# A change to a kernel

A Trainium2 kernel in raw Bass. Each change is traced through the code before it is run; then its result is given, and at the end why.

## The kernel

This version passes the check below. Parts that the changes do not touch are left out, as marked.

~~~python
import numpy as np
import concourse.bass as bass
from concourse import mybir
from contextlib import ExitStack
F32, F16, I32 = mybir.dt.float32, mybir.dt.float16, mybir.dt.int32
ALU = mybir.AluOpType
ACT = mybir.ActivationFunctionType
AX = mybir.AxisListType
P = 128
NODES, EDGES = 3125, 103125
BLOCKS = -(-NODES // P)
NPAD = BLOCKS * P
WIN = 20
RWIN = 19
TILES = -(-EDGES // P)
# ... lines 16 to 22 stand in the diff
F16_TOP = 60000.0
SCALE = 16.0
PAIR_SCALE0 = 1024.0
PAIR_TOP = 30000.0
EPS = 1e-5
PAIRS = EDGE_TILES // GT // 2
SLOT_TILES = 7
SLOTS = SLOT_TILES * P
CAP = 32
SPARE_AT, LAST_AT = 24 * CAP, 25 * CAP
PIECES = 3
SPARE_PAD = 1
ACROSS = 20
FIVE = 5
LANES = FIVE * 25
FIVES = -(-PAIRS // FIVE)
SPREAD = [(q, q * ACROSS, min(PAIRS, (q + 1) * ACROSS)) for q in range(-(-PAIRS // ACROSS))]
TAIL_AT = 4630
KEY_AT = 400
class Tally:
    def __init__(self, sem):
        self.sem, self.n, self.loop = sem, 0, None
    def inc(self, ins):
        ins.then_inc(self.sem, 1)
        self.n += 1
        return ins
    def enter(self, i, per):
        self.loop = (i, per, self.n)
    def leave(self, iterations):
        i, per, n0 = self.loop
        assert self.n - n0 == per, (self.n - n0, per)
        self.n, self.loop = n0 + per * iterations, None
    def now(self):
        return self.n if self.loop is None else self.loop[0] * self.loop[1] + self.n
    def link(self, eng, ins):
        self.inc(ins)
        eng.wait_ge(self.sem, self.now())
        return ins
class Prog:
    def __init__(self, nc, ctx, dram):
# ... lines 63 to 66 left out
        self.h16 = sb("h16", [P, BLOCKS, 2, HID], F16)
        self.work = sb("work", [P, 4 * 5 * HID], F32)
        self.wts = sb("wts", [P, 2, HID], F32)
        self.rows = sb("rows", [P, 3, HID], F32)
        self.ident = sb("ident", [P, P], F32)
        self.cols = sb("cols", [P, 4, BLOCKS], F32)
# ... lines 73 to 75 left out
        self.csig = sb("csig", [P, BLOCKS], F32)
        self.psum = ctx.enter_context(nc.psum_tensor("psum", [P, 8, 512], F32))
        self.n_sem, self.live = 0, []
        self.at = 0
    def sem(self, name):
# ... lines 81 to 86 stand in the diff
        self.nc.all_engine_barrier()
        self.live = []
    def carve(self, start=None):
        if start is not None:
            self.at = start
        whole = self.arena[:, :].bitcast(F32)
        def piece(words, dt=F32, parts=P):
            a = whole[0:parts, self.at:self.at + words]
            self.at += words
            assert self.at <= BLOCKS * NPAD // 2, self.at
            return a if dt == F32 else a.bitcast(dt)
        return piece
class Bodies:
    def __init__(self):
        self.of = {}
    def sync(self, f):
        self.of["sync"] = f
    def gpsimd(self, f):
        self.of["gpsimd"] = f
    def scalar(self, f):
        self.of["scalar"] = f
    def vector(self, f):
        self.of["vector"] = f
    def tensor(self, f):
        self.of["tensor"] = f
def run(p, fast, general=None):
    def body(name):
        def both(e):
# ... lines 115 to 119 left out
            asked = e.value_load(p.flag[0:1, 0:1], min_val=0, max_val=1)
# ... lines 121 to 128 left out
        at = dict(sync=block.sync, gpsimd=block.gpsimd, scalar=block.scalar, vector=block.vector, tensor=block.tensor)
# ... lines 130 to 133 left out
class Serial:
    def __init__(self, p, steps, iterations):
        self.steps, self.iterations = steps, iterations
        self.done, self.dma, self.passed = p.sem("steps"), p.sem("gathered"), p.sem("passed")
    def body(self, e, me):
# ... lines 139 to 154 left out
def held(eng, sem, value, passed):
    eng.wait_ge(sem, value)
    eng.sem_inc(passed)
def bcast(ap, parts, at, n):
    return ap.rearrange("p (n o) -> p n o", o=1).to_broadcast([parts, n, at])
def prepare(p, t):
    nc, d = p.nc, p.d
    s_ld, s_io, s_ps = p.sem("loaded"), p.sem("iota"), p.sem("summed")
    s_sq = p.sem("sqrt")
    block = Bodies()
# ... lines 165 to 176 left out
    def _(e):
        big = dict(allow_small_or_imprecise_dtypes=True)
        e.iota(t.iota_f, [[1, REL * WIN]], base=0, channel_multiplier=0, **big).then_inc(s_io, 1)
        e.iota(t.iota_h, [[1, SLOTS]], base=0, channel_multiplier=0, **big).then_inc(s_io, 1)
        e.memset(p.ident[:, :], 0.0).then_inc(s_io, 1)
        e.wait_ge(s_io, 3)
        e.affine_select(out=p.ident[:, :], in_=p.ident[:, :], compare_op=ALU.not_equal, fill=1.0,
                        base=0, pattern=[[-1, P]], channel_multiplier=1).then_inc(s_io, 1)
# ... lines 185 to 206 left out
        groups = TILES // GT + 1
# ... lines 208 to 230 left out
    def _(e):
        e.wait_ge(s_ld, 13 * 16)
        e.wait_ge(s_sq, 1)
        e.activation(t.sig[:, 0:3], t.sig[:, 0:3], ACT.Exp, scale=-1.0).then_inc(s_sq, 1)
    @block.tensor
    def _(e):
        e.wait_ge(s_sq, 1)
        e.matmul(p.psum[0:1, 0, 0:8], t.ones[:, 0:1], t.bad[:, :], start=True, stop=True).then_inc(s_ps, 1)
# ... lines 239 to 247 left out
    def _(e):
        big = dict(allow_small_or_imprecise_dtypes=True)
        e.iota(t.gen_iota, [[1, GW]], base=0, channel_multiplier=0, **big).then_inc(s_go, 1)
        e.iota(t.gen_starts, [[GW, NW]], base=0, channel_multiplier=0, **big).then_inc(s_go, 1)
def count_relations_general(p, t):
    s_go = p.sem("constants")
    block = Bodies()
# ... lines 255 to 259 left out
        at = t.cnt[:, k * GW:(k + 1) * GW]
# ... lines 261 to 264 left out
    s_z = p.sem("zeroed")
    @block.vector
    def _(e):
        e.wait_ge(s_go, 2)
        e.memset(t.cnt, 0.0).then_inc(s_z, 1)
        e.wait_ge(s_z, 1)
        loop.body(e, "vector")
    @block.tensor
    def _(e):
        loop.body(e, "tensor")
    return block
def edge_weights_general(p, t):
    nc, d = p.nc, p.d
    s_dg, s_sq, s_st = p.sem("degrees"), p.sem("root"), p.sem("stored")
    block = Bodies()
# ... lines 280 to 294 left out
    def _(e):
        store_weights(e, p, t, s_dg, s_st)
    @block.vector
    def _(e):
        v = Tally(p.sem("tail"))
        loop.body(e, "vector")
        finish_weights(e, v, p, t, s_dg, s_sq)
    @block.scalar
    def _(e):
        root_of_degree(e, t, s_dg, s_sq)
    @block.tensor
    def _(e):
        sum_degrees(e, p, t, s_dg)
        loop.body(e, "tensor")
# ... lines 309 to 317 left out
def finish_degrees(e, v, p, t, s_dg, s_sq):
    e.wait_ge(s_dg, 1)
    v.link(e, e.tensor_scalar(t.deg, p.psum[:, 7, 0:BLOCKS], 1.0, None, ALU.add))
    e.sem_inc(s_dg)
    e.wait_ge(s_sq, 1)
    inverse_root(v, e, t.degr, t.deg, t.degt)
    for k, f in ((1, SCALE), (3, 1 / SCALE)):
        v.inc(e.tensor_scalar(p.cols[:, k, :], t.degr, f, None, ALU.mult))
    e.wait_ge(v.sem, v.n)
def root_of_degree(e, t, s_dg, s_sq):
    e.wait_ge(s_dg, 2)
    e.activation(t.degr, t.deg, ACT.Sqrt).then_inc(s_sq, 1)
def sum_degrees(e, p, t, s_dg):
    for b in range(BLOCKS):
# ... lines 332 to 439 stand in the diff
    v.link(e, e.tensor_tensor(tmp, out, out, ALU.mult))
    v.link(e, e.tensor_tensor(tmp, tmp, value, ALU.mult))
    v.link(e, e.tensor_scalar(tmp, tmp, -0.5, 1.5, ALU.mult, ALU.add))
    v.link(e, e.tensor_tensor(out, out, tmp, ALU.mult))
def moments(v, e, x, stats, mv, n, passed):
    for k in range(n):
        v.inc(e.bn_stats(stats[:, k, :], x[:, k, :]))
    held(e, v.sem, v.now(), passed)
# ... lines 448 to 467 stand in the diff
        e.wait_ge(s_v, 1)
        e.dma_start(t.x[0:NODES - whole, BLOCKS - 1, :], d["x"][whole:NODES, :]).then_inc(s_ld, 16)
        e.wait_ge(s_sq, 3)
        e.dma_start(d["x_pad"].rearrange("(b p) f -> p b f", p=P), t.x).then_inc(s_st, 16)
        e.dma_start(d["h16_0"].rearrange("(b p) h f -> p b (h f)", p=P),
                    t.h0[:, :, :, :].rearrange("p b h f -> p b (h f)")).then_inc(s_st, 16)
        e.wait_ge(s_st, 32)
    @block.vector
    def _(e):
# ... lines 477 to 479 left out
        moments(v, e, t.x, t.stats, t.mv, BLOCKS, p.sem("passed"))
        v.link(e, e.tensor_scalar(t.var, t.mv[:, :, 1], EPS, None, ALU.add))
        e.sem_inc(s_sq)
        e.wait_ge(s_sq, 2)
# ... lines 484 to 488 left out
        e.wait_ge(s_v, v.n)
        v.link(e, e.tensor_scalar(t.h0[:, :, 0, :], t.y, 0.0, None, ALU.max))
        v.link(e, e.scalar_tensor_tensor(t.h0[:, :, 1, :], t.y, 0.0, t.h0[:, :, 0, :], ALU.max, ALU.subtract))
        e.sem_inc(s_sq)
    @block.scalar
    def _(e):
# ... lines 495 to 501 stand in the diff
    t.y = c(BLOCKS * RF).rearrange("p (b f) -> p b f", b=BLOCKS)
    t.h0 = c(BLOCKS * RF, F16).rearrange("p (b h f) -> p b h f", b=BLOCKS, h=2)
    t.stats = c(BLOCKS * 6).rearrange("p (b s) -> p b s", b=BLOCKS)
# ... lines 505 to 510 stand in the diff
def adjacency_memory(p, t):
    h = p.h16[:, :, :, :].rearrange("p a b c -> p (a b c)").bitcast(F32)
    w = p.work[:, :]
    n = AT * BLOCKS * WIN // 2
    m = AT * P // 2
    t.slof, t.keyf = h[:, 0:TPAD], h[:, TPAD:2 * TPAD]
    at = 2 * TPAD
# ... lines 518 to 522 left out
    t.gbase = w[:, 0:GPAD].bitcast(I32)
# ... lines 524 to 526 left out
    rest = GPAD + n + 2 * m
    t.away = w[:, rest:rest + ASCAL * P // 2].bitcast(F16).rearrange("p (k n) -> p k n", k=ASCAL)
    rest += ASCAL * P // 2
    c = BLOCKS * WIN // 2
    t.counts = [h[:, at + k * c:at + (k + 1) * c] for k in range(2)] + [
        w[:, rest + k * c:rest + (k + 1) * c] for k in range(2)]
# ... lines 533 to 535 left out
    t.oh_s = [a.bitcast(F16).rearrange("p (k n) -> p k n", k=AT) for a in t.oh_s]
    t.counts = [a.bitcast(F16) for a in t.counts]
def build_adjacency(p, t):
    G = AT // GT
    ROUNDS = EDGE_TILES // AT
# ... lines 541 to 548 stand in the diff
    passed = p.sem("passed")
    block = Bodies()
    @block.sync
    def _(e):
        e.sem_inc(s_put, 16)
        with e.Fori(0, ROUNDS) as i:
            e.wait_ge(s_cv, i + 2)
            e.dma_start(d["pull"][bass.ds(i, 1)].rearrange("g p n -> p (g n)"), t.put).then_inc(s_put, 16)
        e.wait_ge(s_sk, ROUNDS + 2)
        e.dma_start(d["slot_keys"][:, :], t.keys_of_slots).then_inc(s_out, 16)
        e.wait_ge(s_put, 16 * ROUNDS + 16)
# ... lines 560 to 571 stand in the diff
        e.wait_ge(s_ad, v.n)
        n0 = v.n
        regs = [e.alloc_register(f"adj_base{k}") for k in range(2 * G)]
        e.sem_inc(s_st)
        e.sem_inc(s_cv)
        e.sem_inc(s_sk, 2)
        def keys(r, par):
            e.wait_ge(s_key, r * NKEY + 1)
            e.wait_ge(s_src, r + 1)
            e.tensor_copy(t.stage[:, par, :, :], t.columns[:, :, bass.ds(r * AT, AT)]).then_inc(s_st, 1)
            e.wait_ge(s_st, r + 2)
            e.wait_ge(s_mm, r * G + 1)
            for k in range(AT):
                e.tensor_scalar(t.oh_k[par][:, k, :], t.iota_h[:, 0:WIDE], t.stage[:, par, 1, k:k + 1], None,
                                ALU.is_equal).then_inc(s_key, 1)
# ... lines 587 to 606 left out
        def adds(r, par, before):
            for g in range(G):
                base = e.snap(regs[par * G + g], min_val=0, max_val=NODES - 1)
                e.wait_ge(s_ct, r * G + g + 2 * G + 1)
                at = adj[:, :, bass.ds(base, WIN)]
                e.tensor_tensor(at, t.counts[par * G + g].rearrange("p (b w) -> p b w", b=BLOCKS), at, ALU.add).then_inc(s_ad, 1)
                e.wait_ge(s_ad, before + g + 1)
# ... lines 614 to 639 left out
    def _(e):
        e.sem_inc(s_ct, 2 * G)
        e.sem_inc(s_src, 2)
        def sources(r, par):
# ... lines 644 to 691 left out
        def place(r, par):
            e.wait_ge(s_slot, r * GT + GT)
            e.wait_ge(s_sk, r + 1)
            for c0, c1, bank in ((0, 512, 4 + 2 * par), (512, SLOTS, 5 + 2 * par)):
                for k in range(GT):
                    m = e.matmul(p.psum[:, bank, 0:c1 - c0], t.oh_s[par][:, GT + k, :], t.oh_slot[k][:, c0:c1],
                                 start=(k == 0), stop=(k == GT - 1))
            m.then_inc(s_gm, 1)
# ... lines 700 to 722 left out
GB = 5
GROUPS = BLOCKS // GB
GN = GB * P
def general_gcn_memory(p):
    t = Bag()
    edges = edge_columns(p)
# ... lines 729 to 733 left out
    t.pick, t.halves, t.row = c(1, I32), c(HID, F16), c(HID)
# ... lines 735 to 762 left out
    block = Bodies()
    for name in layers[0].of:
        def body(e, name=name):
            for layer in layers:
                layer.of[name](e)
        block.of[name] = body
    return block
def gcn_layer(p, l, fast, before):
# ... lines 771 to 773 left out
    KH = fin // P
# ... lines 775 to 777 left out
    work = p.work[:, :]
# ... lines 779 to 787 left out
    stats = ln[:, 0:6 * GB].rearrange("p (b s) -> p b s", b=GB)
    mv = ln[:, 30:40].rearrange("p (b s) -> p b s", b=GB)
    var, rstd, tmp, cs, ds = ln[:, 40:45], ln[:, 45:50], ln[:, 50:55], ln[:, 55:60], ln[:, 60:65]
    spare = ln[:, 65:66]
    csig = p.csig[:, :]
    bank = p.psum[:, :, :].rearrange("p a b -> p (a b)")
    s_w, s_tb, s_pr, s_wm, s_v, s_a, s_vq, s_st, s_x = (p.sem(n) for n in (
        "weights", "tables", "products", "weighted", "node_ops", "scalar_ops", "asked", "stored", "x"))
    s_hi, s_z = p.sem("high_halves"), p.sem("sums_out")
    s_next = [] if last else [p.sem("next_inputs") for _ in range(GROUPS - 1)]
    s_in = (before.inputs if before else [p.sem("inputs") for _ in range(GROUPS - 1)]) + [p.sem("last_input")]
    passed = p.sem("passed")
    NA = 1 if last else 3
    PARTS = (0, 2), (2, GB)
# ... lines 802 to 807 left out
        loop, s_go = general_aggregate(p, t, l, KH), p.sem("constants")
    block = Bodies()
# ... lines 810 to 1053 left out
    t.root, t.bias = c(RF), c(1)
# ... lines 1055 to 1064 left out
    parts, done = [], None
    for stage in range(4):
        part, done = relation_setup(p, t) if stage == 0 else relation_layer_general(p, t, stage - 1, done)
        parts.append(part)
    block = Bodies()
    for name in parts[0].of:
        def body(e, name=name):
            for part in parts:
                part.of[name](e)
        block.of[name] = body
# ... lines 1075 to 1079 left out
    block = Bodies()
# ... lines 1081 to 1093 left out
    def _(e):
        big = dict(allow_small_or_imprecise_dtypes=True)
        e.iota(t.iota, [[1, REL]], base=0, channel_multiplier=0, **big).then_inc(s_io, 1)
        e.iota(t.gen_iota, [[1, GW]], base=0, channel_multiplier=0, **big).then_inc(s_io, 1)
        e.iota(t.gen_starts, [[GW, NW]], base=0, channel_multiplier=0, **big).then_inc(s_io, 1)
    @block.vector
    def _(e):
        e.wait_ge(s_ld, 4 * 16)
        e.tensor_copy(t.gen_types, t.rels).then_inc(s_ev, 1)
        e.tensor_copy(t.gen_to, t.dsti).then_inc(s_ev, 1)
        for g in range(7):
            n = min(4, BLOCKS - 4 * g)
            e.wait_ge(s_tr, g + 1)
            e.tensor_copy(t.ht[:, g * 512:g * 512 + n * P], p.psum[:, g, 0:n * P]).then_inc(s_ev, 1)
    @block.tensor
    def _(e):
        e.wait_ge(s_r, 16)
        for b in range(BLOCKS):
            m = e.transpose(p.psum[:, b // 4, (b % 4) * P:(b % 4 + 1) * P], t.hrows[:, b, :], p.ident[:, :])
            if b % 4 == 3 or b == BLOCKS - 1:
                m.then_inc(s_tr, 1)
# ... lines 1115 to 1137 left out
        at = t.acc[:, k * GW:(k + 1) * GW]
# ... lines 1139 to 1142 left out
def relation_layer_general(p, t, l, before):
# ... lines 1144 to 1148 left out
    block = Bodies()
# ... lines 1150 to 1159 left out
        to = d["out"] if last else d[f"rows_{l + 1}"]
        parts = [(g, 4 * g, min(BLOCKS, 4 * g + 4)) for g in range(7)]
        whole = BLOCKS - 1 if last else BLOCKS
# ... lines 1163 to 1172 left out
    def _(e):
        e.wait_ge(before, 1)
        loop.body(e, "gpsimd")
    @block.vector
    def _(e):
# ... lines 1178 to 1189 left out
        for g in range(7):
            n = min(4, BLOCKS - 4 * g)
            e.wait_ge(s_fr, g + 2)
            part = p.psum[:, g, 0:n * P].rearrange("p (b f) -> p b f", b=n)
# ... lines 1194 to 1216 left out
def slot_memory(p, t):
# ... lines 1218 to 1220 left out
    at = TAIL_AT + n
    half = SLOTS // 2
    w = p.work[:, :]
    free = t.work_used
# ... lines 1225 to 1227 left out
    keys = (PAIRS * SLOT_TILES + 1) // 2
# ... lines 1229 to 1235 left out
def rank_memory(p, t):
# ... lines 1237 to 1240 left out
    t.place, t.base, t.over, t.tmp = (c(PAIRS * GT) for _ in range(4))
    t.code, t.bits, t.first = (c(PAIRS * GT, I32) for _ in range(3))
    t.start, t.piece = c(PAIRS * GT), c(PAIRS * GT)
    t.lower, t.every, t.none, t.raised = (c(P // 2, F16) for _ in range(4))
    def lanes(words, dt=F32):
# ... lines 1246 to 1255 left out
    t.wrong, t.wrong16, t.high = lanes(2), lanes(1, F16)[:, 0:1], lanes(1)
    t.blocks_i = c(PIECES * FIVES, I32)[0:FIVE]
    return t
def slots(p, t):
    nc, d = p.nc, p.d
# ... lines 1261 to 1267 stand in the diff
    def grid(a):
        return a.rearrange("p (g k) -> p g k", k=GT)
    def flat(a):
        return a.rearrange("p g b -> p (g b)")
    counted = p.psum[0:LANES, 6, 0:FIVES]
    before = p.psum[0:LANES, 6, 32:32 + FIVES]
# ... lines 1274 to 1277 left out
    def _(e):
        e.sem_inc(s_asked)
        e.wait_ge(s_bk, 1)
        e.dma_start(d["spare"][0:1, SPARE_PAD:].rearrange("o (c j s) -> (o j) c s", j=FIVE, s=PIECES),
                    t.blocks_i.rearrange("p (c s) -> p c s", s=PIECES)).then_inc(s_st, 16)
        e.wait_ge(s_st, 16)
    @block.gpsimd
    def _(e):
        ones = ((t.lower, 1.0), (t.every, 1.0), (t.none, 0.0), (t.raised, 512.0), (t.below, 1.0), (t.until, 1.0), (t.member, 1.0))
        for tile, value in ones:
            e.memset(tile, value).then_inc(s_io, 1)
# ... lines 1289 to 1297 left out
        e.wait_ge(s_io, 11)
        for tile in (t.below, t.until):
            v = tile.rearrange("p (j b) -> p j b", b=BLOCKS)
            e.affine_select(out=v, in_=v, compare_op=ALU.is_ge, fill=0.0, base=0, pattern=[[-BLOCKS, FIVE], [0, BLOCKS]],
# ... lines 1302 to 1307 stand in the diff
        iota = t.iota_f[:, 0:BLOCKS].rearrange("p (o b) -> p o b", o=1).to_broadcast([P, PAIRS, BLOCKS])
        for k in range(GT):
            e.tensor_tensor(t.ohb[:, k], bcast(odd(t.shif)[:, :, k], P, BLOCKS, PAIRS), iota, ALU.is_equal).then_inc(s_oh, 1)
        v.inc(e.tensor_copy(t.ident16, p.ident[0:LANES, 0:LANES]))
        v.inc(e.tensor_scalar(grid(t.base), odd(t.shif), BLOCKS - 1.5, float(CAP), ALU.is_gt, ALU.mult))
# ... lines 1313 to 1315 left out
        e.wait_ge(s_ct, 1)
# ... lines 1317 to 1326 left out
        for q, g0, g1 in SPREAD:
# ... lines 1328 to 1343 left out
        for q, g0, g1 in SPREAD:
# ... lines 1345 to 1377 left out
    def _(e):
# ... lines 1379 to 1381 left out
        for c in range(FIVES):
            g0, g1 = c * FIVE, min(PAIRS, (c + 1) * FIVE)
# ... lines 1384 to 1388 left out
        for to, tri in ((before, t.below), (upto, t.until)):
# ... lines 1390 to 1392 left out
        at = 0
        for q, g0, g1 in SPREAD:
# ... lines 1395 to 1397 left out
            for k in range(GT):
                if at >= 6:
                    e.wait_ge(s_used, at - 5)
                to = p.psum[:, at % 6, 0:n]
# ... lines 1402 to 1412 left out
NG = EDGE_TILES // GT
KEYS = REL * RWIN
BATCH = 8
HALF = BATCH // 2
TURN = 2 * BATCH
TP = TURN // 2
TURNS = NG // TURN
REST = NG - TURNS * TURN
RP = REST // 2
NB = 2 * TURNS + 2
G_AHEAD = 4
CHUNKS = [(c, 4 * c, min(BLOCKS, 4 * c + 4)) for c in range(7)]
TURN_BANK = (0, 1, 3, 4, 5)
# ... lines 1426 to 1429 left out
PARTS = HALF
# ... lines 1431 to 1435 left out
    t.rows = c(NPAD).rearrange("p (b f) -> p b f", b=BLOCKS)
    t.ht, t.acc = c(NPAD), c(NPAD)
    t.wr = c(REL * RF).rearrange("p (r o) -> p r o", r=REL)
    t.root, t.bias = c(RF), c(1)
# ... lines 1440 to 1442 left out
    t.pick, t.keys, t.skeys = c(TP * GT, I32), c(TP * GT), c(TP * SLOT_TILES)
    t.gbase = c(GPAD, I32)
# ... lines 1445 to 1454 left out
    t.winv = [p.work[:, q * KEYS * BATCH:(q + 1) * KEYS * BATCH].rearrange("p (g n) -> p g n", g=BATCH) for q in range(2)]
    return t
def relations(p, t):
    d = p.d
    s_ix, s_ky, s_io, s_r0, s_p0, s_x1, s_on, s_tb, s_sb = (p.sem(n) for n in (
        "sources", "keys", "iota", "rows", "pairs", "x1", "ones", "slot_keys", "spare"))
    s_w = p.sem("weights")
    s_wi = [p.sem(f"inverses{k}") for k in range(TP)]
    s_got = [p.sem(f"gathered{k}") for k in range(TP)]
    s_pl = [p.sem(f"pulled{k}") for k in range(G_AHEAD)]
    s_pk, s_oh, s_mm, s_ev, s_ot, s_ad = (p.sem(n) for n in ("picked", "onehots", "sums", "means", "outputs", "added"))
    s_ga, s_gv = p.sem("slots_filled"), p.sem("slots_taken")
    s_tr, s_ht, s_hi, s_lo, s_so = (p.sem(n) for n in ("turned", "columns", "high", "rows_ready", "stored"))
    s_rt, s_rv, s_ab, s_bd, s_sc = (p.sem(n) for n in ("root", "root_added", "absolute", "bounds", "scales"))
    passed = p.sem("passed")
    block = Bodies()
# ... lines 1471 to 1475 left out
    def _(e):
        e.dma_start(t.skey, d["slot_keys"][:, :]).then_inc(s_tb, 16)
        e.dma_start(t.idx, d["src_pt"][:, 0:EDGE_TILES]).then_inc(s_ix, 16)
        e.dma_start(t.key, d["key_pt"][:, 0:EDGE_TILES]).then_inc(s_ky, 16)
        e.dma_start(t.rows, d["rows_0"].rearrange("(b p) f -> p b f", p=P)).then_inc(s_r0, 16)
        e.dma_start(t.pairs, d["pair_0"].rearrange("(b p) h f -> p b (h f)", p=P)).then_inc(s_p0, 16)
        e.dma_start(t.gbase, d["gbase"].partition_broadcast(P)).then_inc(s_ky, 16)
        e.dma_start(t.spare[0:1, SPARE_PAD:], d["spare"][:, SPARE_PAD:SPARE_PAD + PIECES * PAIRS]).then_inc(s_sb, 16)
        def weights(l):
# ... lines 1485 to 1499 stand in the diff
        e.dma_start(t.rows, d["x1"].rearrange("(b p) f -> p b f", p=P)).then_inc(s_x1, 16)
# ... lines 1501 to 1522 stand in the diff
                e.wait_ge(s_ot, l * NB + NB)
                weights(l + 1)
            to = d["out"] if last else d[f"pair_{l + 1}"]
            for c, b0, b1 in CHUNKS:
                e.wait_ge(s_lo, 7 * l + c + 1)
# ... lines 1528 to 1530 left out
                elif b1 < BLOCKS:
                    e.dma_start(to[b0 * P:b1 * P, :].rearrange("(b p) f -> p b f", p=P),
                                t.rows[:, b0:b1, :]).then_inc(s_so, 16)
                else:
                    e.dma_start(to[b0 * P:NODES, :], t.rows[0:NODES - b0 * P, b0, :]).then_inc(s_so, 16)
# ... lines 1536 to 1564 left out
    def _(e):
        regs = [e.alloc_register(f"spare{k}") for k in range(TP * PIECES)]
        e.sem_inc(s_mm, MM0)
        e.wait_ge(s_r0, 16)
        for c, b0, b1 in CHUNKS:
            bank = TURN_BANK[c % 5]
# ... lines 1571 to 1575 left out
        def root(l):
# ... lines 1577 to 1592 left out
        for l in range(3):
            last = l == 2
            def quad(turn, j, c):
                at = turn * TP + (l * PAIRS + j)
                slot = j % G_AHEAD
# ... lines 1598 to 1779 left out
    def _(e):
        v = Tally(p.sem("scaling"))
        regs = [e.alloc_register(f"out_base{k}") for k in range(BATCH)]
# ... lines 1783 to 1790 left out
        def onehots(j):
            for k in range(GT):
                e.tensor_scalar(t.oh[:, j % 2, k, :], t.iota[:, 0:KEYS], t.keys[:, j * GT + k:j * GT + k + 1], None,
                                ALU.is_equal).then_inc(s_oh, 1)
            for c in range(SLOT_TILES):
                at = j * SLOT_TILES + c
                e.tensor_scalar(t.soh[:, j % 2, c, :], t.iota[:, 0:KEYS], t.skeys[:, at:at + 1], None,
                                ALU.is_equal).then_inc(s_oh, 1)
        def mean(l, turn, k):
            h = k // BATCH
            e.wait_ge(s_mm, turn * TURN + (MM0 + l * NG + k + 1))
# ... lines 1802 to 1813 stand in the diff
                    e.wait_ge(s_mm, turn * TURN + (MM0 + l * NG + 2 * j))
                    onehots((j + 1) % TP)
                mean(l, turn, 2 * j)
                if h and j % HALF == HALF - 1:
                    adds(l, turn, h - 1, BATCH)
                mean(l, turn, 2 * j + 1)
        def adds(l, turn, h, groups):
            first = turn * TURN + (l * NG + h * BATCH)
            where = turn * TURN + h * BATCH
            e.load(regs[0:groups], t.gbase[0:1, bass.ds(where, groups)])
            for k in range(groups):
                base = e.snap(regs[k], min_val=0, max_val=NODES - 1)
                to = t.acc[:, bass.ds(base, RWIN)]
# ... lines 1827 to 1841 left out
        for l in range(3):
# ... lines 1843 to 1859 left out
            for c, b0, b1 in CHUNKS:
                part = p.psum[:, TURN_BANK[c % 5], 0:(b1 - b0) * P].rearrange("p (b f) -> p b f", f=RF)
                e.wait_ge(s_tr, 7 * (l + 1) + c + 1)
                if last:
                    e.tensor_tensor(t.rows[:, b0:b1, :], part, t.rows[:, b0:b1, :], ALU.add).then_inc(s_lo, 1)
                else:
                    e.wait_ge(s_hi, 7 * l + c + 1)
                    e.scalar_tensor_tensor(t.pairs[:, b0:b1, RF:], part, t.scale[:, l + 1:l + 2], t.pairs[:, b0:b1, 0:RF],
                                           ALU.mult, ALU.subtract).then_inc(s_lo, 1)
            if not last:
                e.wait_ge(s_pk, PICKS * (l + 1) + 3)
                onehots(0)
    return block
# ... lines 1873 to 1888 stand in the diff
    outside(p, t)
    slot_memory(p, t)
    c = p.carve(0)
    t.typf, t.dstf, t.shif, t.dloc, t.wgt = (c(TPAD) for _ in range(5))
    t.src, t.dst, t.typ, t.shi, t.slo = (c(TPAD, I32) for _ in range(5))
    t.gbf, t.gdiff = c(GPAD), c(GPAD)
# ... lines 1895 to 1916 stand in the diff
        make(f"h16_{l}", (NPAD, 2, RF if l == 0 else HID), F16)
    for l in range(3):
        make(f"rows_{l}", (NPAD, RF), F32)
        make(f"pair_{l}", (NPAD, 2, RF), F16)
# ... lines 1921 to 1923 left out
def build(nc, dram):
    with ExitStack() as ctx:
        p = Prog(nc, ctx, dram)
        scratch(nc, dram)
        t = edge_columns(p)
# ... lines 1929 to 1936 stand in the diff
_F32 = ["x", "g0", "g1", "g2", "beta0", "beta1", "beta2", "b0", "b1", "b2", "b3", "a0", "a1", "a2",
        "W0", "W1", "W2", "W3"]
def kernel(**inputs):
    import concourse.bacc as bacc
# ... lines 1941 to 1949 left out
    spread = np.arange(TPAD * P, dtype=np.int32) * P % NODES
    src, dst, typ = tiles(inputs["src"], spread), tiles(inputs["dst"], -1), tiles(inputs["edge_type_16"], 0)
    for name, a in (("src", src), ("dst", dst), ("typ", typ)):
        given[name + "_pt"] = np.ascontiguousarray(a.reshape(TPAD, P).T)
    gbase = dst[::GT * P].copy()
# ... lines 1955 to 1963 left out
~~~

## The check

Each version is built for the chip and then run in the instruction-level simulator with its race detector on. The run must end, and the outputs must be finite and agree with the reference within bounds. A version can fail by a data race, a semaphore race, a deadlock, NaN or inf, wrong values, a read of memory that it has not written, or a refusal by the build. The simulator fills memory that was never written with NaN and refuses most reads of bytes that still belong to an earlier tile. The race detector takes semaphore waits and drains, with what follows from them, as order. Queue order serves between TensorE's matmuls and transposes, except in the row-tile case below; on another engine it does not order a compute instruction's write after an earlier compute instruction's read, whatever the distance. It also counts as data races, when nothing orders them, two engines on one PSUM bank and 32-partition quadrant, reads included; two matmuls from different row tiles of one tiling mode into one bank and quadrant; and two Pool instructions in which different Q7 cores both read or both write the same 16 partitions, the cores being counted from each operand's start partition. A wait on an engine's compute instruction covers its earlier compute instructions. Most reads of SBUF or PSUM bytes last written under another tensor's name are refused, padding included.

## Change 1, to the kernel above

~~~diff
--- before.py
+++ after.py
@@ -16,7 +16,6 @@
 GT = 4
 TPAD = 816
 GPAD = TPAD // GT
-CHUNK = 48
 EDGE_TILES = 808
 LAST = EDGES - (TILES - 1) * P
 IN_F, HID, REL, RF = 128, 256, 16, 128
@@ -81,6 +80,10 @@
         self.n_sem += 1
         handle = self.nc.alloc_semaphore(f"{name}_{self.n_sem}")
         self.live.append(handle)
+        return handle
+    def lasting(self, name):
+        handle = self.sem(name)
+        self.live.remove(handle)
         return handle
     def end_stage(self):
         self.nc.clear_and_free_semaphores(self.live)
@@ -332,108 +335,88 @@
         m = e.matmul(p.psum[:, 7, b:b + 1], t.cnt[:, b * P:(b + 1) * P], t.ones[0:32, 0:1], start=True, stop=True)
     m.then_inc(s_dg, 1)
 def count_relations(p, t):
-    nc = p.nc
-    G = CHUNK // GT
-    ROUNDS = TPAD // CHUNK
-    s_oh, s_cp, s_mm, s_ad = (p.sem(n) for n in ("onehots", "copied", "counted", "added"))
-    passed = p.sem("passed")
+    d = p.d
+    G = 4
+    NG = EDGE_TILES // GT
+    ROUNDS = -(-NG // G)
+    HALF_AT = 25
+    PER_BANK = 6
+    WIDE = G * RWIN
+    LOAD = 12
+    PARTS = (0, HALF_AT * GT), (HALF_AT * GT, ROUNDS * GT)
+    whole = (BLOCKS - 1) * P
+    s_16, s_hot, s_rest, s_mm, s_ad, s_tail, s_x = (p.sem(n) for n in (
+        "halves", "hot", "rest", "counted", "added", "tail", "x"))
     block = Bodies()
+    def spread(a):
+        return a.rearrange("p (g m k) -> p m g k", g=G, k=GT)
+    def edges(a):
+        return a.rearrange("p (m g k) -> p m g k", g=G, k=GT)
+    def place(m):
+        return m % (8 * PER_BANK) // PER_BANK, m % PER_BANK * WIDE
+    @block.sync
+    def _(e):
+        e.dma_start(t.x[:, 0:BLOCKS - 1, :], d["x"][0:whole, :].rearrange("(b p) f -> p b f", p=P)).then_inc(s_x, 16)
+        e.wait_ge(s_tail, 1)
+        e.dma_start(t.x[0:NODES - whole, BLOCKS - 1, :], d["x"][whole:NODES, :]).then_inc(s_x, 16)
+        e.wait_ge(s_x, 32)
+    @block.gpsimd
+    def _(e):
+        e.memset(t.x[:, BLOCKS - 1, :], 0.0).then_inc(s_tail, 1)
     @block.vector
     def _(e):
-        v = Tally(s_ad)
-        regs = [e.alloc_register(f"cnt_base{k}") for k in range(G)]
-        def onehots(r):
-            e.tensor_tensor(t.all_r[:, bass.ds(r * CHUNK * 32, CHUNK * 32)].rearrange("p (t r) -> p t r", r=32),
-                            t.iota_f[:, 0:32].rearrange("p (o r) -> p o r", o=1).to_broadcast([P, CHUNK, 32]),
-                            bcast(t.typf[:, bass.ds(r * CHUNK, CHUNK)], P, 32, CHUNK), ALU.is_equal).then_inc(s_oh, 1)
-            e.tensor_tensor(t.all_c[:, bass.ds(r * CHUNK * WIN, CHUNK * WIN)].rearrange("p (t w) -> p t w", w=WIN),
-                            t.iota_f[:, 0:WIN].rearrange("p (o r) -> p o r", o=1).to_broadcast([P, CHUNK, WIN]),
-                            bcast(t.dloc[:, bass.ds(r * CHUNK, CHUNK)], P, WIN, CHUNK), ALU.is_equal).then_inc(s_oh, 1)
-        def adds(r, par):
-            e.load(regs, t.gbase[0:1, bass.ds(r * G, G)])
-            e.wait_ge(s_mm, r + 3)
+        regs = [[e.alloc_register(f"cnt_base{q}_{k}") for k in range(LOAD)] for q in range(2)]
+        e.tensor_copy(spread(t.typ16), edges(t.typf)).then_inc(s_16, 1)
+        e.tensor_copy(spread(t.dloc16), edges(t.dloc)).then_inc(s_16, 1)
+        typ, dloc = (a.rearrange("p (g n) -> p g n", g=G) for a in (t.typ16, t.dloc16))
+        e.load(regs[0], t.gbase[0:1, 0:LOAD])
+        e.wait_ge(s_16, 2)
+        for a, z in PARTS:
+            for r in range(REL):
+                e.tensor_scalar(t.hot_r[:, :, r, a:z], typ[:, :, a:z], float(r), None, ALU.is_equal)
+            for w in range(RWIN):
+                one = e.tensor_scalar(t.hot_c[:, :, w, a:z], dloc[:, :, a:z], float(w), None, ALU.is_equal)
+            one.then_inc(s_hot, 1)
+        for n in range(NG):
+            if n % LOAD == 0 and n + LOAD < NG:
+                more = min(LOAD, NG - n - LOAD)
+                e.load(regs[n // LOAD % 2 ^ 1][0:more], t.gbase[0:1, n + LOAD:n + LOAD + more])
+            m, q = n // G, n % G
+            bank, at = place(m)
+            base = e.snap(regs[n // LOAD % 2][n % LOAD], min_val=0, max_val=NODES - 1)
+            to = t.quarters[32 * q:32 * q + REL, bass.ds(base, RWIN)]
+            if q == 0:
+                e.wait_ge(s_mm, m + 1)
+            if n >= G:
+                e.wait_ge(s_ad, n - G + 1)
+            e.tensor_tensor(to, to, p.psum[32 * q:32 * q + REL, bank, at + q * RWIN:at + (q + 1) * RWIN],
+                            ALU.add).then_inc(s_ad, 1)
+    @block.scalar
+    def _(e):
+        e.wait_ge(s_16, 1)
+        typ = t.typ16.rearrange("p (g o n) -> p g o n", g=G, o=1)
+        for a, z in PARTS:
             for g in range(G):
-                base = e.snap(regs[g], min_val=0, max_val=NODES - 1)
-                at = t.cnt[:, bass.ds(base, WIN)]
-                v.link(e, e.tensor_tensor(at, at, p.psum[0:32, par, g * WIN:(g + 1) * WIN], ALU.add))
-        onehots(0)
-        e.sem_inc(s_ad, 2 * G - 1)
-        v.n = 2 * G - 1
-        v.link(e, e.memset(t.cnt, 0.0))
-        with e.Fori(0, ROUNDS // 2) as i:
-            v.enter(i, 2 * G)
-            for par in range(2):
-                onehots(i * 2 + par + 1)
-                adds(i * 2 + par, par)
-            v.leave(ROUNDS // 2)
-        adds(ROUNDS - 1, 0)
-    @block.scalar
-    def _(e):
-        def copy(r, par):
-            held(e, s_oh, r * 2 + 2, passed)
-            held(e, s_mm, r + 1, passed)
-            e.activation(t.now_r[par], t.all_r[:, bass.ds(r * CHUNK * 32, CHUNK * 32)], ACT.Copy).then_inc(s_cp, 1)
-            e.activation(t.now_c[par], t.all_c[:, bass.ds(r * CHUNK * WIN, CHUNK * WIN)], ACT.Copy).then_inc(s_cp, 1)
-        with e.Fori(0, ROUNDS // 2) as i:
-            for par in range(2):
-                copy(i * 2 + par, par)
-        copy(ROUNDS - 1, 0)
+                e.activation(t.hot_r[:, g, REL:, a:z], typ[:, g, :, a:z].to_broadcast([P, 32 - REL, z - a]),
+                             ACT.Copy).then_inc(s_rest, 1)
     @block.tensor
     def _(e):
-        e.sem_inc(s_mm, 2)
-        def count(r, par):
-            e.wait_ge(s_cp, r * 2 + 2)
-            e.wait_ge(s_ad, r * G + G)
-            for k in range(CHUNK):
-                g = k // GT
-                m = e.matmul(p.psum[0:32, par, g * WIN:(g + 1) * WIN], t.now_r[par][:, k * 32:(k + 1) * 32],
-                             t.now_c[par][:, k * WIN:(k + 1) * WIN], start=(k % GT == 0), stop=(k % GT == GT - 1))
-            m.then_inc(s_mm, 1)
-        with e.Fori(0, ROUNDS // 2) as i:
-            for par in range(2):
-                count(i * 2 + par, par)
-        count(ROUNDS - 1, 0)
-    return block
-def window_weights(p, t):
-    nc, d = p.nc, p.d
-    NG = EDGE_TILES // GT
-    LOAD = 8
-    s_dg, s_sq, s_st, s_inv, s_key, s_win, s_seen = (p.sem(n) for n in (
-        "degrees", "root", "stored", "inverse", "keys", "windows", "copied"))
-    block = Bodies()
-    @block.sync
-    def _(e):
-        e.wait_ge(s_key, 1)
-        e.dma_start(d["key_pt"][:, :], t.wgt).then_inc(s_st, 16)
-        e.wait_ge(s_win, NG)
-        e.dma_start(d["winv"].rearrange("g r w -> r g w"), t.windows).then_inc(s_st, 16)
-        e.wait_ge(s_st, 32)
-    def copies(e, regs, first, copy):
-        for g0 in range(first, NG, 2 * LOAD):
-            n = min(LOAD, NG - g0)
-            e.load(regs[0:n], t.gbase[0:1, g0:g0 + n])
-            for k in range(n):
-                base = e.snap(regs[k], min_val=0, max_val=NODES - 1)
-                copy(t.windows[:, g0 + k, :], t.inverse[:, bass.ds(base, RWIN)]).then_inc(s_win, 1)
-    @block.vector
-    def _(e):
-        v = Tally(s_seen)
-        regs = [e.alloc_register(f"win_v{k}") for k in range(LOAD)]
-        e.scalar_tensor_tensor(t.wgt, t.typf, float(RWIN), t.dloc, ALU.mult, ALU.add).then_inc(s_key, 1)
-        v.link(e, e.tensor_scalar(t.inverse, t.cnt[0:REL, :], 1.0, None, ALU.max))
-        e.reciprocal(t.inverse, t.inverse).then_inc(s_inv, 1)
-        e.wait_ge(s_inv, 1)
-        copies(e, regs, 0, e.tensor_copy)
-        finish_degrees(e, v, p, t, s_dg, s_sq)
-    @block.scalar
-    def _(e):
-        regs = [e.alloc_register(f"win_a{k}") for k in range(LOAD)]
-        e.wait_ge(s_inv, 1)
-        copies(e, regs, LOAD, lambda out, at: e.activation(out, at, ACT.Copy))
-        root_of_degree(e, t, s_dg, s_sq)
-    @block.tensor
-    def _(e):
-        sum_degrees(e, p, t, s_dg)
+        e.wait_ge(s_hot, 1)
+        e.wait_ge(s_rest, G)
+        for m in range(ROUNDS):
+            n = min(G, NG - m * G)
+            bank, at = place(m)
+            if m == HALF_AT:
+                e.wait_ge(s_hot, 2)
+                e.wait_ge(s_rest, 2 * G)
+            if m >= 8 * PER_BANK:
+                e.wait_ge(s_ad, (m - 8 * PER_BANK + 1) * G)
+            for k in range(GT):
+                x = e.matmul(p.psum[0:n * 32, bank, at:at + n * RWIN],
+                             t.hot_r[:, 0:n, :, m * GT + k].rearrange("p g r -> p (g r)"),
+                             t.hot_c[:, 0:n, :, m * GT + k].rearrange("p g w -> p (g w)"),
+                             start=(k == 0), stop=(k == GT - 1))
+            x.then_inc(s_mm, 1)
     return block
 def inverse_root(v, e, out, value, tmp):
     v.link(e, e.reciprocal(out, out))
@@ -448,20 +431,99 @@
     for k in range(n):
         v.inc(e.bn_aggr(mv[:, k, :], stats[:, k, :]))
     e.wait_ge(v.sem, v.now())
-ZEROED = 16
+NORM_TO = 9
+EARLY_FROM = 18
 def zero_adjacency(e, p, b0, b1):
     return e.memset(p.arena[:, b0 * NPAD:b1 * NPAD].bitcast(F32), 0.0)
-def first_norm(p, t, fast):
-    nc, d = p.nc, p.d
+def inverses_and_norm(p, t, n):
+    d = p.d
+    s_v, s_sel, s_key, s_dg, s_sq, s_x = (p.sem(k) for k in ("norm", "choice", "keys", "degrees", "roots", "x_stored"))
+    s_inv, s_y, s_hi, s_lo = (p.sem(k) for k in ("inverse", "scaled", "high", "low"))
+    s_z = p.sem("zeroed")
+    p.saved = p.lasting("saved")
+    p.saves = 16 * (2 + GROUPS)
+    block = Bodies()
+    counts = p.psum[:, 7, 0:BLOCKS * (REL + 1)].rearrange("p (b r) -> p b r", b=BLOCKS)
+    @block.sync
+    def _(e):
+        e.dma_start(d["x_pad"].rearrange("(b p) f -> p b f", p=P), t.x).then_inc(s_x, 16)
+        e.wait_ge(s_key, 1)
+        e.dma_start(d["key_pt"][:, :], t.wgt).then_inc(p.saved, 16)
+        e.wait_ge(s_inv, 2)
+        e.dma_start(d["inverse"].rearrange("(b p) r -> p b r", p=P), n.inverse).then_inc(p.saved, 16)
+        for q in range(GROUPS):
+            e.wait_ge(s_lo, q + 1)
+            e.dma_start(d["h16_0"][q * GN:q * GN + GN].rearrange("(b p) h f -> p b (h f)", p=P),
+                        n.h0[:, q * GB:q * GB + GB].rearrange("p b h f -> p b (h f)")).then_inc(p.saved, 16)
+        e.wait_ge(s_x, 16)
+    @block.gpsimd
+    def _(e):
+        e.wait_ge(s_key, 1)
+        for b in (0, 1) + tuple(range(NORM_TO, EARLY_FROM)):
+            zero_adjacency(e, p, b, b + 1).then_inc(s_z, 1)
+        e.wait_ge(s_z, 2 + EARLY_FROM - NORM_TO)
+    @block.vector
+    def _(e):
+        v = Tally(s_v)
+        e.memset(n.choice[:, REL:REL + 1], 1.0).then_inc(s_sel, 1)
+        e.tensor_reduce(n.choice[:, 0:REL], p.ident[:, :].rearrange("p (q r) -> p r q", q=4)[:, 0:REL, :], AX.X,
+                        ALU.add).then_inc(s_sel, 1)
+        e.scalar_tensor_tensor(t.wgt, t.typf, float(RWIN), t.dloc, ALU.mult, ALU.add).then_inc(s_key, 1)
+        moments(v, e, t.x, n.stats, n.mv, BLOCKS, p.sem("passed"))
+        v.inc(e.tensor_scalar(n.value[:, BLOCKS:], n.mv[:, :, 1], EPS, None, ALU.add))
+        e.wait_ge(s_dg, 1)
+        v.link(e, e.tensor_scalar(n.value[:, 0:BLOCKS], counts[:, :, REL], 1.0, None, ALU.add))
+        e.sem_inc(s_sq)
+        e.tensor_scalar(n.inverse, counts[:, :, 0:REL], 1.0, None, ALU.max).then_inc(s_inv, 1)
+        e.wait_ge(s_inv, 1)
+        e.reciprocal(n.inverse, n.inverse).then_inc(s_inv, 1)
+        e.wait_ge(s_sq, 2)
+        inverse_root(v, e, n.root, n.value, n.tmp)
+        for k, f in ((1, SCALE), (3, 1 / SCALE)):
+            v.inc(e.tensor_scalar(p.cols[:, k, :], n.root[:, 0:BLOCKS], f, None, ALU.mult))
+        e.wait_ge(v.sem, v.n)
+        v.link(e, e.tensor_tensor(n.root[:, BLOCKS:], n.root[:, BLOCKS:], p.cols[:, 1, :], ALU.mult))
+        e.wait_ge(s_x, 16)
+        for b in range(BLOCKS):
+            e.tensor_scalar(t.x[:, b, :], t.x[:, b, :], n.mv[:, b, 0:1], n.root[:, BLOCKS + b:BLOCKS + b + 1],
+                            ALU.subtract, ALU.mult).then_inc(s_y, 1)
+        for q in range(GROUPS):
+            a, z = q * GB, (q + 1) * GB
+            e.wait_ge(s_y, z)
+            e.wait_ge(s_hi, q + 1)
+            e.scalar_tensor_tensor(n.h0[:, a:z, 1, :], t.x[:, a:z, :], 0.0, n.h0[:, a:z, 0, :], ALU.max,
+                                   ALU.subtract).then_inc(s_lo, 1)
+        e.wait_ge(s_lo, GROUPS)
+    @block.scalar
+    def _(e):
+        e.wait_ge(s_sq, 1)
+        e.activation(n.root, n.value, ACT.Sqrt).then_inc(s_sq, 1)
+        for q in range(GROUPS):
+            a, z = q * GB, (q + 1) * GB
+            e.wait_ge(s_y, z)
+            e.activation(n.h0[:, a:z, 0, :], t.x[:, a:z, :], ACT.Relu).then_inc(s_hi, 1)
+    @block.tensor
+    def _(e):
+        e.wait_ge(s_sel, 2)
+        for b in range(BLOCKS):
+            m = e.matmul(counts[:, b, :], t.quarters[:, b * P:(b + 1) * P], n.choice, start=True, stop=True)
+        m.then_inc(s_dg, 1)
+    return block
+def weights_and_norm_general(p, t):
+    parts = edge_weights_general(p, t), first_norm_general(p, general_norm_memory(p))
+    block = Bodies()
+    for name in ("sync", "vector", "scalar", "tensor"):
+        def body(e, name=name):
+            for part in parts:
+                if name in part.of:
+                    part.of[name](e)
+        block.of[name] = body
+    return block
+def first_norm_general(p, t):
+    d = p.d
     s_ld, s_v, s_sq, s_st = p.sem("x"), p.sem("norm"), p.sem("roots"), p.sem("stored")
     whole = (BLOCKS - 1) * P
     block = Bodies()
-    if fast:
-        @block.gpsimd
-        def _(e):
-            s_z = p.sem("zeroed")
-            zero_adjacency(e, p, 0, ZEROED).then_inc(s_z, 1)
-            e.wait_ge(s_z, 1)
     @block.sync
     def _(e):
         e.dma_start(t.x[:, 0:BLOCKS - 1, :], d["x"][0:whole, :].rearrange("(b p) f -> p b f", p=P)).then_inc(s_ld, 16)
@@ -495,7 +557,7 @@
         e.wait_ge(s_sq, 1)
         e.activation(t.rstd, t.var, ACT.Sqrt).then_inc(s_sq, 1)
     return block
-def norm_memory(p):
+def general_norm_memory(p):
     t = Bag()
     c = p.carve(26000)
     t.x = c(BLOCKS * RF).rearrange("p (b f) -> p b f", b=BLOCKS)
@@ -505,6 +567,17 @@
     t.mv = c(BLOCKS * 2).rearrange("p (b s) -> p b s", b=BLOCKS)
     t.var, t.rstd, t.tmp = c(BLOCKS), c(BLOCKS), c(BLOCKS)
     return t
+def norm_memory(p, t):
+    n = Bag()
+    c = p.carve(t.free)
+    n.h0 = c(BLOCKS * RF, F16).rearrange("p (b h f) -> p b h f", b=BLOCKS, h=2)
+    n.stats = c(BLOCKS * 6).rearrange("p (b s) -> p b s", b=BLOCKS)
+    n.mv = c(BLOCKS * 2).rearrange("p (b s) -> p b s", b=BLOCKS)
+    n.value, n.root, n.tmp = c(2 * BLOCKS), c(2 * BLOCKS), c(2 * BLOCKS)
+    n.choice = c(REL + 1)
+    n.inverse = c(BLOCKS * REL).rearrange("p (b r) -> p b r", b=BLOCKS)
+    assert p.at <= NORM_TO * NPAD // 2, p.at
+    return n
 AT = 8
 ASCAL = 7
 NKEY = AT + AT - ASCAL
@@ -541,8 +614,9 @@
     WIDE = BLOCKS * WIN
     d = p.d
     adj = p.arena[:, :].rearrange("p (b n) -> p b n", b=BLOCKS)
-    s_z, s_src, s_key, s_mm, s_ct, s_ad, s_st, s_df = (p.sem(n) for n in (
-        "zeroed", "sources", "keys", "outer", "counts", "added", "staged", "away"))
+    p.live.append(p.saved)
+    s_go, s_z, s_src, s_key, s_mm, s_ct, s_ad, s_st, s_df = (p.sem(n) for n in (
+        "saves_landed", "zeroed", "sources", "keys", "outer", "counts", "added", "staged", "away"))
     s_s2, s_slot, s_gm, s_gv, s_cv, s_km, s_sk, s_put, s_out = (p.sem(n) for n in (
         "slots_staged", "slots", "placed", "placed_taken", "ones_kept", "slot_keys", "slot_keys_kept", "pull_stored",
         "keys_stored"))
@@ -560,12 +634,15 @@
         e.wait_ge(s_out, 16)
     @block.gpsimd
     def _(e):
-        zero_adjacency(e, p, ZEROED, ZEROED + 3).then_inc(s_z, 1)
+        e.wait_ge(p.saved, p.saves)
+        e.sem_inc(s_go)
+        zero_adjacency(e, p, 2, 5).then_inc(s_z, 1)
     @block.vector
     def _(e):
         v = Tally(s_ad)
         v.inc(e.memset(t.ones_h, 1.0))
-        zero_adjacency(e, p, ZEROED + 3, BLOCKS).then_inc(s_z, 1)
+        e.wait_ge(s_go, 1)
+        zero_adjacency(e, p, 5, NORM_TO).then_inc(s_z, 1)
         e.wait_ge(s_z, 2)
         for b in range(BLOCKS):
             v.inc(e.tensor_copy(adj[:, b, b * P:(b + 1) * P], p.ident[:, :]))
@@ -1261,7 +1338,7 @@
     s_io, s_oh, s_ct, s_ex, s_up, s_dg, s_rk, s_used = (p.sem(n) for n in (
         "constants", "blocks", "counted", "extras", "summed_up", "spread", "ranked", "used"))
     s_un, s_tb, s_wr, s_fl, s_bk, s_st = (p.sem(n) for n in ("under", "table", "wrong", "flags", "blocks_out", "stored"))
-    s_asked = p.sem("asked")
+    s_asked, s_clear = p.sem("asked"), p.sem("cleared")
     block = Bodies()
     def odd(a):
         return a[:, 0:PAIRS * 2 * GT].rearrange("p (g two k) -> p g two k", two=2, k=GT)[:, :, 1, :]
@@ -1302,6 +1379,11 @@
                             channel_multiplier=1).then_inc(s_io, 1)
         e.affine_select(out=t.member, in_=t.member, compare_op=ALU.is_ge, fill=0.0, base=0, pattern=[[-BLOCKS, FIVE]],
                         channel_multiplier=1).then_inc(s_io, 1)
+        e.wait_ge(s_ct, 1)
+        e.memset(t.quarters, 0.0).then_inc(s_clear, 1)
+        for b in range(EARLY_FROM, BLOCKS):
+            zero_adjacency(e, p, b, b + 1).then_inc(s_clear, 1)
+        e.wait_ge(s_clear, 1 + BLOCKS - EARLY_FROM)
     @block.vector
     def _(e):
         v = Tally(p.sem("slots"))
@@ -1485,15 +1567,22 @@
             e.dma_start(t.wr, d["W"][l].rearrange("r f o -> f r o")).then_inc(s_w, 16)
             e.dma_start(t.root, d["root"][l]).then_inc(s_w, 16)
             e.dma_start(t.bias, d["bias"][l].rearrange("(o b) -> o b", b=1)).then_inc(s_w, 16)
-        def inverses(j, rows):
+        bases = [e.alloc_register(f"inverse_base{k}") for k in range(TURN)]
+        def windows_of(first, groups):
+            e.load(bases[0:groups], t.gbase[0:1, first])
+        def inverses(j):
             at = 2 * j % BATCH
-            e.dma_start(t.winv[j // HALF][:, at:at + 2, :], d["winv"][rows].rearrange("g r w -> g (r w)")
-                        .partition_broadcast(P)).then_inc(s_wi[j], 16)
+            for g in range(2):
+                base = e.snap(bases[2 * j + g], min_val=0, max_val=NODES - 1)
+                e.dma_start(t.winv[j // HALF][:, at + g, :], d["inverse"][bass.ds(base, RWIN), :].rearrange("n r -> (n r)")
+                            .partition_broadcast(P)).then_inc(s_wi[j], 16)
         def pull(slot, rows):
             e.dma_start(t.pull[:, slot, :], d["pull"][rows].rearrange("g p n -> p (g n)")).then_inc(s_pl[slot], 16)
         weights(0)
+        e.wait_ge(s_ky, 32)
+        windows_of(slice(0, TURN), TURN)
         for j in range(TP):
-            inverses(j, slice(2 * j, 2 * j + 2))
+            inverses(j)
         for j in range(G_AHEAD):
             pull(j, slice(j, j + 1))
         e.wait_ge(s_tr, 7)
@@ -1501,22 +1590,25 @@
         for l in range(3):
             last = l == 2
             with e.Fori(0, TURNS - 1) as i:
+                windows_of(bass.ds(i * TURN + TURN, TURN), TURN)
                 for j in range(TP):
                     e.wait_ge(s_ga, i * (TP * FILLS) + (l * PAIRS + j + 1) * FILLS)
                     pull(j % G_AHEAD, bass.ds(i * TP + (j + G_AHEAD), 1))
                     e.wait_ge(s_ev, i * TURN + (EV0 + l * NG + 2 * j + 2))
-                    inverses(j, bass.ds(i * TURN + (TURN + 2 * j), 2))
+                    inverses(j)
+            windows_of(slice(TURNS * TURN, NG), REST)
             for j in range(TP + RP - G_AHEAD):
                 n = (TURNS - 1) * TP + j
                 e.wait_ge(s_ga, (l * PAIRS + n + 1) * FILLS)
                 pull(j % G_AHEAD, slice(n + G_AHEAD, n + G_AHEAD + 1))
                 if n + TP < PAIRS:
                     e.wait_ge(s_ev, EV0 + l * NG + 2 * n + 2)
-                    inverses(j % TP, slice(2 * (n + TP), 2 * (n + TP) + 2))
+                    inverses(j % TP)
             if not last:
+                windows_of(slice(0, TURN), TURN)
                 for n in range(PAIRS - TP, PAIRS):
                     e.wait_ge(s_ev, EV0 + l * NG + 2 * n + 2)
-                    inverses(n % TP, slice(2 * (n % TP), 2 * (n % TP) + 2))
+                    inverses(n % TP)
                 e.wait_ge(s_ga, (l + 1) * PAIRS * FILLS)
                 for j in range(G_AHEAD):
                     pull(j, slice(j, j + 1))
@@ -1802,12 +1894,12 @@
             e.scalar_tensor_tensor(t.agg[h % 2][:, :, k % BATCH, :],
                                    p.psum[:, k % 2, 0:KEYS].rearrange("p (r w) -> p r w", r=REL),
                                    t.back[:, l:l + 1],
-                                   t.winv[h % 2][:, k % BATCH, :].rearrange("p (r w) -> p r w", r=REL),
+                                   t.winv[h % 2][:, k % BATCH, :].rearrange("p (w r) -> p r w", r=REL),
                                    ALU.mult, ALU.mult).then_inc(s_ev, 1)
         def means(l, turn, h, pairs, ahead):
             for j in range(h * HALF, h * HALF + pairs):
                 slot = j % TP
-                e.wait_ge(s_wi[slot], turn * 16 + 16 * (l * len(range(slot, PAIRS, TP)) + j // TP + 1))
+                e.wait_ge(s_wi[slot], turn * 32 + 32 * (l * len(range(slot, PAIRS, TP)) + j // TP + 1))
                 if j < ahead:
                     if (j + 1) % HALF == 0:
                         e.wait_ge(s_pk, turn * 6 + (PICKS * l + 3 * ((j + 1) // HALF) + 3))
@@ -1873,16 +1965,9 @@
 class Bag:
     pass
 def outside(p, t):
-    h = p.h16[:, :, :, :].rearrange("p a b c -> p (a b c)").bitcast(F32)
     t.cnt = p.work[0:32, GPAD:GPAD + NPAD]
-    at = 2 * TPAD + SLOTS // 2 + 4 * AT
-    def piece(words, parts=P):
-        nonlocal at
-        at += words
-        return h[0:parts, at - words:at]
-    t.now_r = [piece(CHUNK * 32 // 2).bitcast(F16) for _ in range(2)]
-    t.now_c = [piece(CHUNK * WIN // 2).bitcast(F16) for _ in range(2)]
-    assert at <= TAIL_AT, at
+    t.quarters = p.work[:, GPAD:GPAD + NPAD]
+    t.typ16, t.dloc16 = (p.work[:, GPAD + NPAD + k * TPAD // 2:GPAD + NPAD + (k + 1) * TPAD // 2].bitcast(F16) for k in range(2))
 def edge_columns(p):
     t = Bag()
     adjacency_memory(p, t)
@@ -1895,22 +1980,23 @@
     t.iota_f = c(REL * WIN)
     t.sig, t.red, t.bad, t.ones, t.deg = c(4), c(10), c(8), c(1), c(BLOCKS)
     t.degr, t.degt = c(BLOCKS), c(BLOCKS)
-    t.cnt4 = c(GT * NPAD // 2, F16).rearrange("p (k n) -> p k n", k=GT)
     t.gen_oh, t.gen_iota, t.gen_dst, t.gen_starts = c(GW), c(GW), c(NW), c(NW)
     t.gen_rel, t.gen_relt, t.gen_part, t.gen_sum = c(32), c(P, parts=32), c(NW), c(1)
     t.free = before = p.at
-    t.inverse = t.cnt4[0:REL].rearrange("p k n -> p (k n)").bitcast(F32)[:, 0:NPAD]
     t.gains = c(6 * HID).rearrange("p (k o) -> p k o", k=6)
     c = p.carve(before)
-    t.all_r, t.all_c = c(TPAD * 32 // 2, F16), c(TPAD * WIN // 2, F16)
-    t.windows = t.all_r[0:REL, :].bitcast(F32)[:, 0:EDGE_TILES // GT * RWIN].rearrange("p (g w) -> p g w", w=RWIN)
+    c = p.carve(5 * TPAD)
+    t.x = c(BLOCKS * RF).rearrange("p (b f) -> p b f", b=BLOCKS)
+    t.hot_r = c(32 * TPAD // 2, F16).rearrange("p (g r n) -> p g r n", g=4, r=32)
+    t.hot_c = c(RWIN * TPAD // 2, F16).rearrange("p (g w n) -> p g w n", g=4, w=RWIN)
+    assert p.at <= EARLY_FROM * NPAD // 2, p.at
     return t
 def scratch(nc, dram):
     def make(name, shape, dt):
         dram[name] = nc.dram_tensor(name, shape, dt).ap()
     make("w_pt", (P, TPAD), F32)
     make("key_pt", (P, TPAD), F32)
-    make("winv", (EDGE_TILES // GT, REL, RWIN), F32)
+    make("inverse", (NPAD, REL), F32)
     make("x_pad", (NPAD, RF), F32)
     make("x1", (NPAD, RF), F32)
     for l in range(4):
@@ -1929,8 +2015,7 @@
         run(p, prepare(p, t))
         run(p, slots(p, rank_memory(p, t)), Bodies())
         run(p, count_relations(p, t), count_relations_general(p, t))
-        run(p, window_weights(p, t), edge_weights_general(p, t))
-        run(p, first_norm(p, norm_memory(p), True), first_norm(p, norm_memory(p), False))
+        run(p, inverses_and_norm(p, t, norm_memory(p, t)), weights_and_norm_general(p, t))
         run(p, build_adjacency(p, t), Bodies())
         run(p, gcn_layers(p, True), gcn_layers(p, False))
         run(p, relations(p, pair_memory(p)), relations_general(p, relation_memory(p)))
~~~

### Trace

**1. Hunks in order.**
- `CHUNK` is removed.
- `lasting` is added: a semaphore kept out of `live`.
- `count_relations` is rewritten: unrolled, new `t.hot_r`, `t.hot_c`, `t.typ16`, `t.dloc16`, `t.quarters`, PSUM banks 0–7, the load of `t.x`. `window_weights` is removed.
- `inverses_and_norm` is new: bank 7, `p.saved`, stores of `x_pad`, `key_pt`, `inverse`, `h16_0`, Pool zeroing of blocks 0, 1, 9–17. The general path joins two old bodies.
- `norm_memory` is split in two.
- `build_adjacency`: `s_go`, zeroing of blocks 2–8 only.
- `slots`: Pool zeroes `t.quarters` and blocks 18–24.
- `relations`: windows come from `d["inverse"]` by register, two DMAs per slot, waits of 32, layout `(w r)`.
- `outside`, `edge_columns`, `scratch`, `build`: new layout and stage order.

**2. Arena layout, in F32 words.** A block is 3200/2 = 1600 words. The ten `TPAD` columns end at 8160. Then 408 + 320 + 23 + 25 + 50 gives 8986, and `t.free` adds 2·GW + 3·NW + 161; `GW` and `NW` are left out. `t.x` takes 4080–7280, over `src`, `dst`, `typ`, `shi`. `hot_r` takes 7280–20336 and `hot_c` 20336–28088, within 18·1600 = 28800. `norm_memory` needs 3200+150+50+150+17+400 = 3967 words, so its assert needs `t.free` ≤ 10433; this cannot be formed.

**3. Does `hot_r` destroy something the fast path reads later?** It covers `slo`, `gbf`, `iota_f`, `ones`, `deg`, `gains`. The new fast stages read `typf` (0–816), `dloc` (2448–3264), `wgt` (3264–4080), `gbase` and `p.ident`, all outside. `build_adjacency` zeroes the whole arena in both versions, so nothing there outlives it.

**4. `slots`, Pool zeroing.** Blocks 18–24 are words 28800–40000, and `t.quarters` is `work[:, 204:3404]`. The only order is `e.wait_ge(s_ct, 1)`. Can `rank_memory` or `slot_memory` tiles still be live there? Their carve start and several sizes are left out, so the printed lines decide nothing. The Pool memsets use 128 partitions from partition 0, so each Q7 core keeps its own 16.

**5. `count_relations`, shapes.** NG = 202, ROUNDS = 51, last round n = 2. `spread` gives m = 816/16 = 51; `PARTS` is (0,100), (100,204). The index `m*GT+k` peaks at 203. With k = 3 the F16 stride over `(g r)` is uniform: 32·204 = 6528 per g. Six columns of 76 make 456 ≤ 512. Vector writes `hot_r` rows 0–15 and Scalar rows 16–31, disjoint bytes, both after `s_16`. The matmuls wait `s_hot` 1 and `s_rest` 4, then 2 and 8 at m = 25. `typ16` lies at work words 3404–3812 and is written before it is read.

**6. Which bank does each round write?** `place(m)` returns `m % 48 // 6, m % 6 * 76`.
- m = 0: bank 0, columns 0–75.
- m = 1: bank 0, columns 76–151.
- m = 5: bank 0, columns 380–455.
- m = 6: bank 1. m = 25: bank 4, column 76.
- m = 48, 49, 50: bank 0 again, columns 0, 76, 152.

Six consecutive rounds share one bank, each writing partitions 0–127, all four quadrants.

**7. Is TensorE kept off a bank while VectorE reads it?** VectorE at n = 0 executes `e.wait_ge(s_mm, m + 1)` with value 1, then reads `p.psum[0:16, 0, 0:19]`, bank 0, quadrant 0. That wait puts the read after round 0 only. TensorE's waits before round 1 are none: `m == HALF_AT` is false and `m >= 8 * PER_BANK` is false. No wait orders round 1's matmuls into bank 0, columns 76–151, against the read at n = 0, in either direction. The `s_ad` wait on VectorE (`n >= G`) concerns its own adds only. The Trainium skill, "PSUM — Partial Sum Buffer", states that a TensorE write and a VectorE read on one bank and quadrant collide even at disjoint columns, and that guards must go by bank and quadrant. The check counts such a pair as a race.

**8. Does the program's timing supply order?** VectorE issues both `PARTS` before its first add, so in time TensorE has probably finished rounds 0–24 when n = 0 reads. The detector takes only waits and drains as order: VectorE has observed `s_mm` ≥ 1, and rounds 1–5 signal values 2–6, which it has not waited for. The pair stays unordered on every schedule. The middle repeats it: the read for m = 25 (wait 26) against rounds 26–29 in bank 4. At the end, m = 48 waits `s_ad` ≥ 4, covering reads of round 0 only, while reads for rounds 1–5 (n = 4..23) of bank 0 are unordered with its write. The removed code alternated banks by `par` and waited `s_ad` every round; those waits went with it. This is a PSUM bank conflict.

**9. Adds into `t.quarters`.** Quarter q is rewritten at n + 4 after `s_ad` ≥ n + 1; other quarters are other partitions. One input is SBUF and one PSUM, both starting at 32q. `base` + 19 ≤ 3143 < 3200. This part closes. Counts: `s_mm` reaches 51, `s_ad` 202, the largest TensorE wait is 12, so no hang.

**10. `inverses_and_norm`.** `counts` is 25·17 = 425 columns of bank 7, read by VectorE alone after `s_dg`. `choice` sums identity columns r, 32+r, 64+r, 96+r, matching the quarters; rows 16–31 of each quarter stay zero for the degree column. Pool zeroes blocks 0–1 (`typf`, part of `dloc`) after `s_key`, which follows their read. `wgt` and `t.x` lie in blocks 2–4, untouched here. The in-place write of `t.x` waits `s_x` 16 for the `x_pad` store and follows the statistics through `v`. `p.saved` gets 2 + 5 stores, 112 = `p.saves`.

**11. `build_adjacency`.** Pool waits for the full 112, then raises `s_go`; zeroing of blocks 2–8, which hold `wgt`, `inverse` and `h0`, follows the stores. Blocks 0–1, 9–17, 2–8 and 18–24 cover all 25. On the general path `p.saved` stays unused.

**12. `relations`.** `KEYS` = 304 = 19 rows × 16, stored as (node, relation), read as `(w r)`. Each slot gets two DMAs of 16 and the wait is scaled to 32. The refill waits `s_ev` for both means of that slot, so no later increment fills an earlier wait. `t.gbase` is read after `s_ky` 32. RP = 5, so the tail issues five `inverses` from ten registers. Whether the Sync engine has 16 free registers, or the build accepts this much unrolled code, the Trainium skill does not say.

**13. Weighing.** A build refusal (step 2's assert, registers) or an overlap in `slots` (step 4) would come earlier, but neither follows from a printed line. The conflict of steps 7–8 follows from printed lines and holds on every schedule once the fast `count_relations` runs: round 1's matmul and VectorE's first add share bank 0, quadrant 0, unordered. The forecast is a data race there.

Verdict before the run: it fails with a data race (chance of passing: 10 in 100).

### Result

The version failed with a data race.

~~~text
PsumBankConflict: PSUM bank conflict (core 0): DVE READ(psum) and the earlier PE WRITE(psum) both use PSUM bank 0, partitions 0-31, and nothing orders them: the earlier instruction is PE instruction #200 and engine DVE is only synchronized with PE instructions through #180.
Prior Instruction I-3077 :  PE Matmult out=[dt.float32@psum_set+380:[[4096, 128], [1, 76]]] in=[dt.float16@arena_set+40695:[[80000, 128], [204, 76]], dt.float16@arena_set+14583:[[80000, 128], [204, 128]]] start_tensor_calc=False stop_tensor_calc=True tile_size=(128, 128) tile_position=(0, 0)  update:S[counted_26]++1
Current Instruction I-841 : DVE TensorTensor out=[dt.float32@work_set:R[DVE_tmp_846][[5120, 16], [1, 19]]] in=[dt.float32@work_set:R[DVE_tmp_846][[5120, 16], [1, 19]], dt.float32@psum_set:[[4096, 16], [1, 19]]] op=AluOpType.add  update:S[added_27]++1
~~~

## Trying a fix

Step 7 found it. The read at column 0 is the add of `n = 0`; the PE write at `psum_set+380` is round 5 (5·76), and #200 lies five rounds of four matmuls past #180, round 0's last. Both sides need bank-wide waits, including the reuse of bank 0 at `m = 48`.

~~~diff
--- before.py
+++ after.py
@@ -387,5 +387,5 @@
             to = t.quarters[32 * q:32 * q + REL, bass.ds(base, RWIN)]
             if q == 0:
-                e.wait_ge(s_mm, m + 1)
+                e.wait_ge(s_mm, min(ROUNDS, (m // PER_BANK + 1) * PER_BANK))
             if n >= G:
                 e.wait_ge(s_ad, n - G + 1)
@@ -411,5 +411,5 @@
                 e.wait_ge(s_rest, 2 * G)
             if m >= 8 * PER_BANK:
-                e.wait_ge(s_ad, (m - 8 * PER_BANK + 1) * G)
+                e.wait_ge(s_ad, (m // PER_BANK - 7) * PER_BANK * G)
             for k in range(GT):
                 x = e.matmul(p.psum[0:n * 32, bank, at:at + n * RWIN],
~~~

Each read now follows every matmul of its bank's six rounds, and rounds 48 to 50 wait for `s_ad` 24, the reads of rounds 0 to 5. No cycle arises: those reads need only `s_mm` 6, and the last ones need 51. Spaces and totals stay. The main risk is a fault hidden behind this one in `inverses_and_norm`, the adjacency stage or the register-driven windows of `relations`, where left-out lines matter. Chance of passing: 72 in 100.

The patched version passed the check.

The run confirms the pair of hunks; neither was tested alone, and the patched version was not run on a chip. Real waits by bank cure the fault. What goes is VectorE's adding of early rounds while TensorE fills later rounds of that bank. "six rounds" is false for rounds 48 to 50, which are three. "need only `s_mm` 6" omits `e.wait_ge(s_ad, n - G + 1)`. The printed code shows no further place with this fault.

## Why change 1 failed

The rule comes from the message and from the Trainium skill, "PSUM — Partial Sum Buffer": two engines on one bank and quadrant collide even at disjoint columns, so the guard goes by bank and quadrant. The old kernel alternated banks by `par` and waited on `s_mm` and `s_ad` every round.

On a chip an overlap raises `PSUM_COLLISION` and corrupts reads. The reported pair likely falls apart in time; whether the reuse pair overlaps depends on timing that is not shown (not run).

The trace in hindsight. Step 7 decided it, with the bank map of step 6. Step 13 named round 1's matmul; the message names round 5's, which step 8 listed as equally unordered. The second fault, in step 8 (round 48 waiting `s_ad` ≥ 4), is absent from the patched version; no run reported it by itself.

Step 3 is false at "`build_adjacency` zeroes the whole arena in both versions": it zeroed blocks 16–24 before and zeroes blocks 2–8 now; earlier stages zero the rest. Step 6 is false for bank 0's second use at "Six consecutive rounds share one bank, each writing partitions 0–127": only rounds 48 to 50 go there, and round 50, with `n` = 2, writes partitions 0–63. Steps 2 and 4 rested on left-out lines, and step 12 left the registers open. The patched version keeps all those lines, so the assert, the registers and the zeroing in `slots` satisfy the check.

To carry over. When several accumulation rounds are packed into one PSUM bank, check that each read on another engine is ordered, by a wait on either side, against every matmul into the same bank and quadrant, not only those of its own round. Check too that the writer returning to the bank waits for all earlier reads of the quadrants it writes.
